# A change to a kernel

A Trainium2 kernel in raw Bass. Each change is traced through the code before it is run; then its result is given, and at the end why.

## The inputs

From the reference program:

~~~python
kernel_name = 'mk_decoder_postln_d1_seqx_r4_95dfd9'
~~~

The reference program's inputs, by name, type and shape:

~~~text
x: float32 [16, 256, 512]
ctx_2048: float32 [16, 256, 512]
L0_attn_Wq: float32 [512, 512]
L0_attn_Wk: float32 [512, 512]
L0_attn_Wv: float32 [512, 512]
L0_attn_Wo: float32 [512, 512]
L0_attn_bo: float32 [512]
L0_attn_lq1: float32 [16]
L0_attn_lq2: float32 [16]
L0_attn_lk1: float32 [16]
L0_attn_lk2: float32 [16]
L0_xattn_decay: float32 [1, 16, 1]
L0_ffn_W_fc: float32 [2048, 512]
L0_ffn_W_proj: float32 [512, 2048]
~~~

## The kernel

This version passes the check below. Parts that the changes do not touch are left out, as marked.

~~~python
import itertools
from contextlib import ExitStack
import concourse.bass as bass
from concourse import mybir
import numpy as np
F32 = mybir.dt.float32
F32R = mybir.dt.float32r
BF16 = mybir.dt.bfloat16
I32 = mybir.dt.int32
ALU = mybir.AluOpType
ACT = mybir.ActivationFunctionType
AX = mybir.AxisListType.X
P = 128
B, S, D = 16, 256, 512
T = B * S
SB = 512
NSB = T // SB
TT = SB // P
KC = D // P
H = 16
HD = D // H
QD = HD // 2
LANES = P // H
G = SB // LANES
HID = 2048
HC = HID // P
WGROUP = 64
FMAX = float(np.finfo(np.float32).max)
FEPS = float(np.finfo(np.float32).eps)
LN_EPS = 1e-5
LAM_INIT = 0.8 - 0.6 * float(np.exp(-0.3 * 12))
QSCALE = float(QD) ** -0.5
# ... lines 33 to 40 stand in the diff
    return (t % 4) * 2 + t // 4
def later(i):
    return not (isinstance(i, int) and i == 0)
def program(nc, x_in, xt_in, ctx_in, w_qkvo, bo, lq1, lq2, lk1, lk2, decay, fc_in, proj_in, out):
    x_t = x_in.rearrange("b s d -> (b s) d").rearrange("(i t p) d -> i p t d", i=NSB, p=P)
    out_t = out.rearrange("b s d -> (b s) d").rearrange("(i t p) d -> i p t d", i=NSB, p=P)
    q_scr = nc.dram_tensor("q_scr", [NSB, D, SB], F32, kind="Internal").ap()
    k_scr = nc.dram_tensor("k_scr", [NSB, LANES, D, G], F32, kind="Internal").ap()
    v_scr = nc.dram_tensor("v_scr", [NSB, LANES, D, G], F32, kind="Internal").ap()
    o_scr = nc.dram_tensor("o_scr", [NSB, LANES, D, G], F32, kind="Internal").ap()
    wo_scr = nc.dram_tensor("wo_scr", [2, P, KC, D], F32, kind="Internal").ap()
    d_scr = nc.dram_tensor("d_scr", [P, 4, G // 4 * H], F32, kind="Internal").ap()
    w1_scr = nc.dram_tensor("w1_scr", [NSB, P, 2 * D], F32, kind="Internal").ap()
    w2_scr = nc.dram_tensor("w2_scr", [NSB, P, 2 * D], F32, kind="Internal").ap()
    with ExitStack() as stack:
        def sem(name):
            return stack.enter_context(nc.semaphore(name))
# ... lines 58 to 63 left out
                spot[r] = region[r]
        def sb(r, name, shape, dt):
            size = int(np.prod(shape[1:])) * (2 if dt == BF16 else 4)
            where = spot[r]
            spot[r] += (size + 31) // 32 * 32
            return nc.alloc_sbuf_tensor_at(name, shape, dt, offset=where)
        ident = sb("s", "ident", [P, P], F32)
        ones = sb("s", "ones", [P, 1], F32)
        lvec = sb("s", "lvec", [P, 4, QD], F32)
        lprod = sb("s", "lprod", [P, 2, QD], F32)
        lsum = sb("s", "lsum", [P, 2], F32)
        lexp = sb("s", "lexp", [P, 2], F32)
        lam = sb("s", "lam", [P, 1], F32)
        row_max = sb("s", "row_max", [P, 2, G // 2], F32)
        row_sum = sb("s", "row_sum", [P, 2, G // 2], F32)
# ... lines 79 to 94 stand in the diff
        ln_x = sb("s", "ln_x", [P, TT], F32)
        ln_rs = sb("s", "ln_rs", [P, TT], F32)
        h_ms = sb("s", "h_ms", [P, TT], F32)
        h_rs = sb("s", "h_rs", [P, TT], F32)
        dec = sb("s", "dec", [P, KC], F32)
        wh = sb("x", "wh", [P, 3, KC, D], F32R)
        wl = sb("x", "wl", [P, 3, KC, D], F32R)
        xth = sb("x", "xth", [P, 2, KC, SB], F32R)
        spot_x = spot["x"]
        x_raw = sb("x", "x_raw", [P, 2, KC, SB], F32)
        spot["x"] = spot_x
        xtl = sb("x", "xtl", [P, 2, KC, SB], F32R)
        f_sb = sb("x", "f_sb", [P, 3, SB], F32)
        w_in = sb("x", "w_in", [P, 2 * D], F32)
        qbd = sb("y", "qbd", [P, LANES, H, G], F32)
        dbd = sb("z", "dbd", [P, LANES, G, H], F32)
        k2 = sb("c", "k2", [P, 2 * H, G], F32)
        v2 = sb("c", "v2", [P, HD, G], F32)
# ... lines 113 to 116 left out
        o_sb = sb("c", "o_sb", [P, HD, G], F32)
# ... lines 118 to 136 left out
        dbd_q = sb("x", "dbd_q", [P, LANES, G // 4, H], F32)
# ... lines 138 to 140 left out
        vo = sb("x", "vo", [P, HD, G], F32)
        xb = sb("x", "xb", [P, TT, D], F32)
        bob = sb("x", "bob", [P, D], F32)
        cx = sb("x", "cx", [P, KC, SB], F32)
        x2n = sb("x", "x2n", [P, TT, D], F32)
# ... lines 146 to 156 left out
        res = sb("c", "res", [P, TT, D], F32)
# ... lines 158 to 162 left out
        ps_t = stack.enter_context(nc.psum_tensor("ps_t", [P, 512], F32))
        id_set = sem("id_set")
        const_ok = sem("const_ok")
# ... lines 166 to 168 left out
        zeroed = sem("zeroed")
        passed = sem("passed")
        xa_ld = sem("xa_ld")
        wq_part = [sem(f"wq_part{k}") for k in range(KC - 1)]
        x_part = [sem(f"x_part{k}") for k in range(KC - 1)]
        xt_hi, xt_lo = sem("xt_hi"), sem("xt_lo")
        f_ps, f_ev = sem("f_ps"), sem("f_ev")
        f_wr = [sem(f"f_wr{n}") for n in range(3)]
        qbd_ld = sem("qbd_ld")
        k2_ld, v2_ld, dbd_ld = sem("k2_ld"), sem("v2_ld"), sem("dbd_ld")
        d_tr, o_wr = sem("d_tr"), sem("o_wr")
        d_wr, dbd_q_ld = sem("d_wr"), sem("dbd_q_ld")
        s_ps = sem("s_ps")
        s_neg, s_y, s_add, s_max, s_cap = (sem(n) for n in ("s_neg", "s_y", "s_add", "s_max", "s_cap"))
        s_sub, s_exp, s_sum = sem("s_sub"), sem("s_exp"), sem("s_sum")
        s_inv, s_p1, s_p2, s_diff = sem("s_inv"), sem("s_p1"), sem("s_p2"), sem("s_diff")
        av_ps = sem("av_ps")
# ... lines 186 to 191 stand in the diff
        wt_b, wt_sg = sem("wt_b"), sem("wt_sg")
        wt_ps = sem("wt_ps")
        wt_gs, wt_pn = sem("wt_gs"), sem("wt_pn")
        wt_md, wt_qs = sem("wt_md"), sem("wt_qs")
        wt_wr = sem("wt_wr")
        wo_ld, bo_ld, dec_ld = (sem(n) for n in ("wo_ld", "bo_ld", "dec_ld"))
        w1_ld = [sem(f"w1_ld{n}") for n in range(2)]
        w2_ld = [sem(f"w2_ld{n}") for n in range(2)]
        ot_ld, xb_ld, cx_ld = sem("ot_ld"), sem("xb_ld"), sem("cx_ld")
        ot_hi, ot_lo = sem("ot_hi"), sem("ot_lo")
        xb_bias = sem("xb_bias")
        cx_sq = sem("cx_sq")
        scanned = sem("scanned")
        rs_ps = sem("rs_ps")
        op_ps = sem("op_ps")
        y_done, y_st = sem("y_done"), sem("y_st")
        n_step = sem("n_step")
        x1_done = sem("x1_done")
        z_done, z_cap, z_st = sem("z_done"), sem("z_cap"), sem("z_st")
        x2_done = sem("x2_done")
        x2_cp = sem("x2_cp")
        xx_ps, xx_hi, xx_lo = sem("xx_ps"), sem("xx_hi"), sem("xx_lo")
        f1_ps = sem("f1_ps")
        r_done, h_done, hh_done, hl_done = sem("r_done"), sem("h_done"), sem("hh_done"), sem("hl_done")
        hq_done, ha_done = sem("hq_done"), sem("ha_done")
        f2_ps = sem("f2_ps")
        f2_ev = sem("f2_ev")
        f2_tile = sem("f2_tile")
        ms_ps = sem("ms_ps")
        m_step = sem("m_step")
        o1_done, o1_st = sem("o1_done"), sem("o1_st")
# ... lines 223 to 244 stand in the diff
        AT_SUMS = (4, 5, 10, 10)
        LATE = NSB - 1
        def is_late(i):
            return isinstance(i, int) and i == LATE
        def mix_bank(i, c):
            return ps_t[:] if is_late(i) else ps_o[:]
        def o_tile(i):
            return vo if is_late(i) else o_sb
        def o_squares(i):
            return late_sq if is_late(i) else o_sq
        def o_chunk(i, c):
            return o_tile(i)[:].rearrange("p e (j g) -> p e j g", j=4)[:, :, :, 4 * c:4 * (c + 1)]
        def sums_bank(u, r):
            return ps_o[:] if u and r else ps_t[:]
        def half(r):
            return slice(r * D, (r + 1) * D)
        def proj_bank(i, t):
            return ps_o[:] if later(i) else (ps_f[:, 0, :], ps_f[:, 1, :], ps_t[:], ps_o[:])[t]
        def scan_bank(i, t):
            return ps_o[:] if t % 2 else ps_t[:]
        def x2_bank(i, t):
            return ps_o[:] if t % 2 else ps_t[:]
# ... lines 267 to 293 left out
        def _(sp):
# ... lines 295 to 299 left out
            def hold(*waits):
                for n, (signal, value) in enumerate(waits):
                    if n and not isinstance(value, int):
                        sp.sem_inc(passed, 1)
                    sp.wait_ge(signal, value)
# ... lines 305 to 315 left out
            def v2_load(i):
                hold(*([(av_ps, at(i, 16, 0))] if later(i) else []),
                     *f_written(i, (9, 10, 11)))
                for t in range(LANES):
                    at_t = H * (2 * (t % 4) + t // 4)
                    sp.dma_start(v2[at_t:at_t + H, :, :],
                                 v_scr[i, t].rearrange("(h e) g -> h e g", e=HD)).then_inc(v2_ld, 16)
            def first_half_load(i):
                hold(*([(s_ps, at(i, 16, 0))] if later(i) else [(zeroed, 2)]),
# ... lines 325 to 330 left out
            def dbd_load(i, lanes=range(LANES)):
                hold((d_tr, i + 1))
# ... lines 333 to 335 left out
            def o_write(i):
                hold((o_done, at(i, 4, 4)))
                sp.dma_start(o_scr[i].rearrange("t (a e) g -> (t a) e g", e=HD), o_tile(i)[:]).then_inc(o_wr, 16)
            def late_spill():
                sp.wait_ge(d_tr, LATE + 1)
                sp.dma_start(d_scr[:].rearrange("p c n -> p (c n)"),
                             late_dt[:].rearrange("p g h -> p (g h)")).then_inc(d_wr, 16)
                sp.wait_ge(d_wr, 16)
                hold(*f_written(LATE, (9, 10, 11)))
                for t in range(LANES):
                    at_t = H * (2 * (t % 4) + t // 4)
                    sp.dma_start(vo[at_t:at_t + H, :, :],
                                 v_scr[LATE, t].rearrange("(h e) g -> h e g", e=HD)).then_inc(v2_ld, 16)
            def dbd_q_load(c):
                if c == 0:
                    sp.wait_ge(zeroed, 3)
                else:
                    sp.wait_ge(av_ps, at(LATE, 16, 4 * c))
                for t in range(LANES):
                    sp.dma_start(dbd_q[H * t:H * (t + 1), t, :, :].rearrange("p g h -> p (g h)"),
# ... lines 356 to 427 left out
            sp.dma_start(xb[:], x_t[0]).then_inc(xb_ld, 16)
# ... lines 429 to 441 left out
            hold((x2_done, TT))
            sp.dma_start(xb[:], x_t[1]).then_inc(xb_ld, 16)
            def body_b(i, prep, fin):
# ... lines 445 to 450 left out
                if prep:
                    hold((op_ps, at(i, TT, 2 * TT)), (o_wr, at(i, 16, 48)))
                    ot_load(i + 2)
                if fin:
                    hold((o2_done, at(i, TT, 0)))
                    sp.dma_start(out_t[i - 1], res[:]).then_inc(out_wr, 16)
                if prep:
                    hold((rs_ps, at(i, TT, 2 * TT)))
                    cx_load(i + 2)
                    hold((x2_done, at(i, TT, 2 * TT)))
                    sp.dma_start(xb[:], x_t[i + 2]).then_inc(xb_ld, 16)
                if i == 2:
                    dbd_q_load(1)
                if i == 4:
                    o_write(LATE)
# ... lines 466 to 470 left out
            for t in (0, 2):
                hold((o2_done, at(NSB - 1, TT, t + 2)))
                sp.dma_start(out_t[NSB - 1][:, t:t + 2, :], res[:, t:t + 2, :]).then_inc(out_wr, 16)
            sp.wait_ge(out_wr, 16 * (NSB + 1))
        @block.tensor
        def _(pe):
            pe.wait_ge(id_set, 2)
            def project(i, n, par):
# ... lines 479 to 483 left out
                for k in range(KC):
                    if n % 4 == 0 and not later(i):
                        pe.wait_ge(wtr_lo, n + k + 1)
                    for w, xx in ((wh, xth), (wh, xtl), (wl, xth)):
                        last = nc.tensor.matmul(ps_f[:, n % 2, :], w[:, n // 4, k, cols], xx[:, par, k, :],
                                                start=(k == 0 and xx is xth and w is wh),
                                                stop=(k == KC - 1 and w is wl))
                last.then_inc(f_ps, 1)
            def scores(i, c, first, end):
                if first == 0:
# ... lines 494 to 499 left out
                for n in range(first, end):
# ... lines 501 to 508 left out
            def mix(i, c, first, end):
                if first == 0:
# ... lines 511 to 516 left out
                for n in range(first, end):
                    gq, jj = n // 4, n % 4
                    b8, b7 = jj // 2, jj % 2
                    last = nc.tensor.matmul(mix_bank(i, c)[32 * jj:32 * (jj + 1), gq * P:(gq + 1) * P],
                                            v2[:, :, jj * 16 + 4 * c + gq],
                                            dbd[:, :, (4 * c + gq) * 4 + b7 * 2 + b8, :],
                                            start=True, stop=True)
                    if gq == 3:
                        last.then_inc(av_ps, 1)
            def late_mix(i, c):
                pe.wait_ge(dbd_q_ld, 128 * (c + 1))
                if c == 0:
                    pe.wait_ge(v2_ld, at(LATE, 128, 128))
                if c == 0:
                    pe.wait_ge(z_done, at(i + 1, TT, TT - 1))
# ... lines 532 to 538 stand in the diff
                    last = nc.tensor.matmul(mix_bank(LATE, c)[32 * jj:32 * (jj + 1), gq * P:(gq + 1) * P],
                                            vo[:, :, jj * 16 + 4 * c + gq],
                                            dbd_q[:, :, gq * 4 + b7 * 2 + b8, :],
                                            start=True, stop=True)
                    if gq == 3:
                        last.then_inc(av_ps, 1)
            def w_sums(i, u, r):
                pe.wait_ge(wt_b, at(i, 2, u + 1))
                if u and r:
                    if later(i) and not (isinstance(i, int) and i == 1):
                        pe.wait_ge(av_cp, at(i - 1, 4, 0))
                elif u or r or later(i):
                    pe.wait_ge(wt_gs, at(i, 4, 2 * u + r))
                if not later(i):
                    pe.wait_ge(const_ok, 5)
                nc.tensor.matmul(sums_bank(u, r), blk[:], w_b[:, half(r)], start=True, stop=True).then_inc(wt_ps, 1)
            def project_first():
                for k in range(KC):
                    pe.wait_ge(wtr_lo, k + 1)
                    pe.wait_ge(xt_lo, k + 1)
                    for n in range(2):
                        for w, xx in ((wh, xth), (wh, xtl), (wl, xth)):
                            last = nc.tensor.matmul(ps_f[:, n, :], w[:, 0, k, n * P:(n + 1) * P], xx[:, 0, k, :],
                                                    start=(k == 0 and xx is xth and w is wh),
                                                    stop=(k == KC - 1 and w is wl))
# ... lines 564 to 579 left out
            def out_project(i, t, beside=None):
# ... lines 581 to 595 left out
                for k in range(KC):
                    for a, w in ((oth, woh), (oth, wol), (otl, woh)):
                        last = nc.tensor.matmul(proj_bank(i, t), a[:, k, rows], w[:, k, :],
                                                start=(k == 0 and w is woh and a is oth),
                                                stop=(k == KC - 1 and a is otl))
# ... lines 601 to 617 left out
            def x2_transpose(i, t):
                bank = x2_bank(i, t)
                pe.wait_ge(x2_done, at(i, TT, TT))
# ... lines 621 to 627 left out
                for k in range(KC):
                    last = nc.tensor.transpose(bank[:, k * P:(k + 1) * P], x2n[:, t, k * P:(k + 1) * P], ident[:])
                last.then_inc(xx_ps, 1)
            def up(i, j):
# ... lines 632 to 638 left out
                for k in range(KC):
                    for xx in (x2h, x2l):
                        last = nc.tensor.matmul(ps_f[:, j % 2, :], w1[:, j // 2, k, (j % 2) * P:(j % 2 + 1) * P], xx[:, k, :],
                                                start=(k == 0 and xx is x2h), stop=(k == KC - 1 and xx is x2l))
                last.then_inc(f1_ps, 1)
            def down(i, j):
# ... lines 645 to 652 left out
                for t in range(TT):
                    for a in (hh, hl):
                        last = nc.tensor.matmul(ps_s[:, t, :], a[:, j % 4, t * P:(t + 1) * P], w2[:, j, :],
                                                start=(j == 0 and a is hh), stop=(j == HC - 1 and a is hl))
                last.then_inc(f2_ps, 1)
            def down_last():
                i = NSB - 1
                for t in range(TT):
                    if t == TT - 1:
                        mean_square(i)
                    for j in range(HC - LAG, HC):
                        if t == 0:
                            pe.wait_ge(hh_done, at(i, HC, j + 1))
                            pe.wait_ge(hl_done, at(i, HC, j + 1))
                        for a in (hh, hl):
                            last = nc.tensor.matmul(ps_s[:, t, :], a[:, j % 4, t * P:(t + 1) * P], w2[:, j, :],
                                                    start=False, stop=(j == HC - 1 and a is hl))
                    last.then_inc(f2_tile, 1)
            def mean_square(i):
                if not later(i):
# ... lines 673 to 679 stand in the diff
                last.then_inc(ms_ps, 1)
            scores(NSB - 1, 0, 0, FULL)
            scores(NSB - 1, 1, 0, FULL)
            mix(NSB - 2, 0, 0, G // 4)
            mix(NSB - 2, 1, 0, G // 4)
            mix(NSB - 2, 2, 0, G // 4)
            scores(NSB - 1, 2, 0, FULL)
            mix(NSB - 2, 3, 0, G // 4)
            for t in range(TT):
                out_project(0, t)
            scores(NSB - 1, 3, 0, FULL)
            for t in range(TT):
                scan_transpose(0, t)
            for t in range(TT):
                x2_transpose(0, t)
            def body_b(i, prep, fin, ahead):
                for j in range(HC):
                    up(i, j)
                    if j == 0 and fin:
                        mean_square(i - 1)
                    if prep and j == HC - 2:
                        if i == 2:
                            pe.wait_ge(av_cp, at(LATE, 4, 1))
# ... lines 703 to 708 left out
                    if prep:
                        if j in AT_PROJ:
                            out_project(i + 1, AT_PROJ.index(j))
                        if j in AT_SCAN:
                            if i in (3, 4) and j == AT_SCAN[0]:
                                pe.wait_ge(av_cp, at(LATE, 4, i))
                            scan_transpose(i + 1, AT_SCAN.index(j))
                if not prep:
# ... lines 717 to 724 left out
        def _(act):
            def w_upper(m, k):
# ... lines 727 to 730 left out
                nc.scalar.activation(weight_part(m, k, wh, 0), weight_raw(m)[:, k, :], ACT.Copy,
                                     scale=QSCALE if m == 0 else 1.0).then_inc(wtr_hi, 1)
# ... lines 733 to 764 left out
            def mixed(i, c):
# ... lines 766 to 768 left out
                nc.scalar.activation(o_squares(i)[:].rearrange("p (j g e) -> p j g e", j=4, e=HD),
# ... lines 770 to 846 left out
            act.wait_ge(d_tr, NSB - 1)
# ... lines 848 to 859 left out
            def body_b(i, prep, fin, ahead):
                for j in range(HC):
                    if prep and j == HC - 1:
# ... lines 863 to 866 left out
                    if prep and j == HC - 1:
                        x2_upper(i + 1, 2)
                        x2_upper(i + 1, 3)
                    if not prep or j != HC - 2:
                        hidden_square(i, j)
                    if prep:
# ... lines 873 to 878 left out
                    if not later(i) and j in LATE_EXP:
                        exps(LATE, LATE_EXP[j])
                    if (i, j - 1) in LATE_MIX:
                        mixed(LATE, LATE_MIX[i, j - 1])
                    if j == (6 if later(i) else 9):
                        act.wait_ge(x2_done, at(i, TT, TT))
                        if fin:
# ... lines 886 to 888 left out
                        nc.scalar.activation(x2c[:], x2n[:], ACT.Copy).then_inc(x2_cp, 1)
                if prep:
                    act.wait_ge(f2_ps, at(i, HC, HC))
                if fin:
# ... lines 893 to 895 left out
                for t in range(TT):
                    if not prep:
                        act.wait_ge(f2_tile, t + 1)
                    nc.scalar.activation(res[:, t, :], ps_s[:, t, :], ACT.Copy).then_inc(f2_ev, 1)
            phase_b(act, body_b)
        @block.vector
        def _(v):
            def w_lower(m, k):
                v.wait_ge(wtr_hi, 4 * m + k + 1)
                nc.vector.scalar_tensor_tensor(out=weight_part(m, k, wl, 1), in0=weight_raw(m)[:, k, :],
                                               scalar=QSCALE if m == 0 else 1.0,
                                               in1=weight_part(m, k, wh, 0).bitcast(F32), op0=ALU.mult,
                                               op1=ALU.subtract).then_inc(wtr_lo, 1)
            def x_lower(i, par, k):
                v.wait_ge(xt_hi, at(i, KC, k + 1))
                nc.vector.tensor_tensor(xtl[:, par, k, :], x_raw[:, par, k, :],
                                        xth[:, par, k, :].bitcast(F32), ALU.subtract).then_inc(xt_lo, 1)
# ... lines 913 to 918 left out
            def lam_make():
                v.wait_ge(lam_ld, 64)
                lv = lvec[:].rearrange("p (a b) n -> p a b n", b=2)
                nc.vector.tensor_tensor(lprod[:], lv[:, :, 0, :], lv[:, :, 1, :], ALU.mult).then_inc(lam_step, 1)
                v.wait_ge(lam_step, 1)
                nc.vector.tensor_reduce(out=lsum[:], in_=lprod[:], op=ALU.add, axis=AX).then_inc(lam_step, 1)
                v.wait_ge(lam_exp, 1)
                nc.vector.tensor_tensor(lam[:], lexp[:, 0:1], lexp[:, 1:2], ALU.subtract).then_inc(lam_step, 1)
                v.wait_ge(lam_step, 3)
                nc.vector.tensor_scalar(lam[:], lam[:], LAM_INIT, None, ALU.add).then_inc(lam_step, 1)
                v.wait_ge(lam_step, 4)
            def soft_first(i, c):
# ... lines 931 to 939 left out
                nc.vector.scalar_tensor_tensor(out=y, in0=st[:], scalar=0.0, in1=y, op0=ALU.max,
                                               op1=ALU.add).then_inc(s_add, 1)
# ... lines 942 to 946 left out
                nc.vector.scalar_tensor_tensor(out=y, in0=y, scalar=FMAX,
                                               in1=mx.unsqueeze(2).to_broadcast([P, G // 2, 2 * H]),
                                               op0=ALU.min, op1=ALU.subtract).then_inc(s_sub, 1)
            def soft_second(i, c):
# ... lines 951 to 954 left out
                nc.vector.tensor_reduce(out=row_sum[:, c % 2, :], in_=sc[:, c % 2, :, :], op=ALU.add,
# ... lines 956 to 962 left out
                if s == 0:
                    nc.vector.tensor_tensor(p1[:, groups, :], kept, inv.unsqueeze(2).to_broadcast([P, G // 2, H]),
                                            ALU.mult).then_inc(s_p1, 1)
                    v.wait_ge(s_p1, at(i, 2, c + 1))
                    return
                nc.vector.scalar_tensor_tensor(out=st[:, :, 0:H], in0=kept, scalar=lam[:],
                                               in1=inv.unsqueeze(2).to_broadcast([P, G // 2, H]),
                                               op0=ALU.mult, op1=ALU.mult).then_inc(s_p2, 1)
                v.wait_ge(s_p2, at(i, 2, gh + 1))
                nc.vector.tensor_tensor(p1[:, groups, :], p1[:, groups, :], st[:, :, 0:H],
                                        ALU.subtract).then_inc(s_diff, 1)
                v.wait_ge(s_diff, at(i, 2, gh + 1))
            def late_turn(c):
                v.wait_ge(s_ps, at(LATE, 16, 4 * (c + 1)))
# ... lines 977 to 979 left out
            def late_clean(c):
                y = late[:, c, :, :]
                if c == 0:
                    v.wait_ge(s_y, at(LATE, 4, 4))
                    v.wait_ge(wt_qs, 4 * NSB)
                nc.vector.tensor_scalar(late_neg[:], y, 0.0, -FMAX, ALU.min, ALU.max).then_inc(s_neg, 1)
                v.wait_ge(s_neg, at(LATE, 4, c + 1))
                nc.vector.scalar_tensor_tensor(out=y, in0=y, scalar=0.0, in1=late_neg[:], op0=ALU.max,
                                               op1=ALU.add).then_inc(s_add, 1)
            def late_shift(c):
                y = late[:, c, :, :]
                mx = row_max[:, c % 2, :]
                v.wait_ge(s_add, at(LATE, 4, c + 1))
                nc.vector.tensor_reduce(out=mx, in_=y, op=ALU.max, axis=AX).then_inc(s_max, 1)
                v.wait_ge(s_max, at(LATE, 4, c + 1))
                nc.vector.tensor_scalar(mx, mx, FMAX, None, ALU.min).then_inc(s_cap, 1)
                v.wait_ge(s_cap, at(LATE, 4, c + 1))
                nc.vector.scalar_tensor_tensor(out=y, in0=y, scalar=FMAX,
                                               in1=mx.unsqueeze(2).to_broadcast([P, G // 2, 2 * H]),
                                               op0=ALU.min, op1=ALU.subtract).then_inc(s_sub, 1)
            def late_second(c):
                n, s, gh = LATE_ORDER.index(c), c // 2, c % 2
                inv = row_inv[:, c % 2, :]
                v.wait_ge(s_exp, at(LATE, 4, c + 1))
                nc.vector.tensor_reduce(out=row_sum[:, c % 2, :], in_=late[:, c, :, :], op=ALU.add,
                                        axis=AX).then_inc(s_sum, 1)
                v.wait_ge(s_sum, at(LATE, 4, n + 1))
                nc.vector.reciprocal(inv, row_sum[:, c % 2, :]).then_inc(s_inv, 1)
                v.wait_ge(s_inv, at(LATE, 4, n + 1))
                kept = late[:, c, :, s * H:(s + 1) * H]
                if s == 0:
                    nc.vector.tensor_tensor(kept, kept, inv.unsqueeze(2).to_broadcast([P, G // 2, H]),
                                            ALU.mult).then_inc(s_p1, 1)
                    return
                nc.vector.scalar_tensor_tensor(out=kept, in0=kept, scalar=lam[:],
                                               in1=inv.unsqueeze(2).to_broadcast([P, G // 2, H]),
                                               op0=ALU.mult, op1=ALU.mult).then_inc(s_p2, 1)
                v.wait_ge(s_p1, at(LATE, 2, gh + 1))
                v.wait_ge(s_p2, at(LATE, 2, gh + 1))
                first = late[:, gh, :, 0:H]
                nc.vector.tensor_tensor(first, first, kept, ALU.subtract).then_inc(s_diff, 1)
            def late_diff_turn():
                v.wait_ge(s_diff, at(LATE, 2, 2))
# ... lines 1023 to 1026 left out
                last.then_inc(d_tr, 1)
            def diff_turn(i):
# ... lines 1029 to 1031 left out
                nc.vector.transpose(dt[:].rearrange("p (n m) a -> p n m a", m=2),
                                    p1[:].rearrange("p g h -> p (g h)").rearrange("p (n m a) -> p n m a", m=2, a=H)
                                    ).then_inc(d_tr, 1)
            def mixed_turn(i, c):
                v.wait_ge(av_ps, at(i, 16, 4 * (c + 1)))
                if c == 0 and later(i):
                    v.wait_ge(o_wr, at(i, 16, 0))
                nc.vector.transpose(o_chunk(i, c).rearrange("p e j g -> p g j e"),
                                    mix_bank(i, c).rearrange("p (g j e) -> p g j e", g=4, j=4)).then_inc(av_cp, 1)
            def square_sum(i, c):
                v.wait_ge(av_sq, at(i, 4, c + 1))
                nc.vector.tensor_reduce(out=o_ms[:].rearrange("p (j g) -> p j g", j=4)[:, :, 4 * c:4 * (c + 1)],
                                        in_=o_squares(i)[:].rearrange("p (j g e) -> p j g e", j=4, e=HD), op=ALU.add,
                                        axis=AX).then_inc(o_red, 1)
            def rms_seed(i):
# ... lines 1047 to 1056 stand in the diff
                v.wait_ge(wt_ps, at(i, 4, done))
                if u or later(i):
                    v.wait_ge(wt_qs, at(i, 4, 2 * u + r - 1))
                nc.vector.tensor_scalar(gscale[:, half(r)], sums_bank(u, r), 1.0 / WGROUP, 1e-8, ALU.mult,
                                        ALU.max).then_inc(wt_gs, 1)
                v.wait_ge(wt_gs, at(i, 4, done))
                nc.vector.scalar_tensor_tensor(out=w_b[:, half(r)], in0=gscale[:, half(r)], scalar=257.0 / 512.0,
                                               in1=w_b[:, half(r)], op0=ALU.mult, op1=ALU.is_lt).then_inc(wt_pn, 1)
            def body(i, par, do_2, do_1):
                if do_1:
                    soft_first(i - 1, 0)
                    soft_first(i - 1, 1)
                if do_2:
                    mixed_turn(i - 2, 0)
                if do_1:
# ... lines 1072 to 1100 left out
                    soft_second(i - 1, 3)
                    diff_turn(i - 1)
                w_signs(i, 1, 1)
                if not later(i):
                    lam_make()
            phase_a(v, body)
            def out_lower(i):
                v.wait_ge(ot_ld, at(i, 64, 64))
                v.wait_ge(ot_hi, i + 1)
                if later(i):
                    v.wait_ge(op_ps, at(i, TT, 0))
                nc.vector.tensor_tensor(otl[:], ot[:], oth[:].bitcast(F32), ALU.subtract).then_inc(ot_lo, 1)
            def add_projection(i, t):
                v.wait_ge(op_ps, at(i, TT, t + 1))
                v.wait_ge(xb_bias, at(i, TT, t + 1))
# ... lines 1116 to 1139 stand in the diff
            def scan(i, chunks):
                for k in chunks:
                    v.wait_ge(cx_sq, at(i, TT, k + 1))
                    for b in range(SB // S):
                        piece = cx[:, k, b * S:(b + 1) * S]
                        nc.vector.tensor_tensor_scan(out=piece, data0=dec[:, k:k + 1].to_broadcast([P, S]),
                                                     data1=piece, initial=0.0, op0=ALU.mult,
                                                     op1=ALU.add).then_inc(scanned, 1)
            def add_scan(i, t):
                v.wait_ge(rs_ps, at(i, TT, t + 1))
                if t == 0:
                    v.wait_ge(x1_done, at(i, TT, TT))
                nc.vector.scalar_tensor_tensor(out=xb[:, t, :], in0=scan_bank(i, t), scalar=1.0, in1=xb[:, t, :],
                                               op0=ALU.add, op1=ALU.mult).then_inc(z_done, 1)
                v.wait_ge(z_done, at(i, TT, t + 1))
                nc.vector.tensor_scalar(xb[:, t, :], xb[:, t, :], SCAN_CLAMP, -SCAN_CLAMP, ALU.min,
                                        ALU.max).then_inc(z_cap, 1)
                v.wait_ge(z_cap, at(i, TT, t + 1))
                nc.vector.bn_stats(stats[:, t, :], xb[:, t, :]).then_inc(z_st, 1)
# ... lines 1159 to 1165 stand in the diff
                v.wait_ge(xx_hi, at(i, TT, t + 1))
                cols = slice(t * P, (t + 1) * P)
                nc.vector.tensor_tensor(x2l[:, :, cols], x2_bank(i, t).rearrange("p (k t) -> p k t", k=KC),
                                        x2h[:, :, cols].bitcast(F32), ALU.subtract).then_inc(xx_lo, 1)
            def hidden_lower(i, j):
                v.wait_ge(hh_done, at(i, HC, j + 1))
                v.wait_ge(h_done, at(i, HC, j + 1))
                if j >= 4 or later(i):
                    v.wait_ge(f2_ps, at(i, HC, j - 3))
                nc.vector.tensor_tensor(hl[:, j % 4, :], h_sb[:, j % 4, :], hh[:, j % 4, :].bitcast(F32),
                                        ALU.subtract).then_inc(hl_done, 1)
            def hidden_sum(i, j):
                v.wait_ge(hq_done, at(i, HC, j + 1))
                if j == 1:
                    if later(i):
                        v.wait_ge(ms_ps, i)
                else:
                    v.wait_ge(ha_done, at(i, HC - 1, j - 1))
# ... lines 1184 to 1210 stand in the diff
            mixed_turn(NSB - 2, 1)
            square_sum(NSB - 2, 0)
            mixed_turn(NSB - 2, 2)
            square_sum(NSB - 2, 1)
            out_lower(0)
            late_turn(2)
            mixed_turn(NSB - 2, 3)
            square_sum(NSB - 2, 2)
            square_sum(NSB - 2, 3)
            rms_seed(NSB - 2)
            add_projection(0, 0)
            add_projection(0, 1)
            v.wait_ge(dec_ld, 64)
            scan(0, range(2))
            add_projection(0, 2)
# ... lines 1226 to 1234 left out
            def body_b(i, prep, fin, ahead):
# ... lines 1236 to 1239 left out
                for j in range(HC):
                    if prep and j == HC - 1:
# ... lines 1242 to 1246 left out
                    if fin:
                        if j == 0:
                            hidden_rms(i - 1)
                    if prep and j in AT_PROJ:
                        add_projection(i + 1, AT_PROJ.index(j))
                    if fin:
# ... lines 1253 to 1257 left out
                    if prep:
# ... lines 1259 to 1277 left out
                    if (i, j) in LATE_MIX:
                        mixed_turn(LATE, LATE_MIX[i, j])
                    if (i, j - 2) in LATE_MIX:
                        square_sum(LATE, LATE_MIX[i, j - 2])
                    if (i, j) == (4, 4):
                        rms_seed(LATE)
                if prep:
                    x2_lower(i + 1, 2)
                    x2_lower(i + 1, 3)
                hidden_sum(i, HC - 1)
            phase_b(v, body_b)
            hidden_rms(NSB - 1)
            for t in range(TT):
                add_hidden(NSB - 1, t)
            out_norm(NSB - 1)
        @block.gpsimd
        def _(pool):
            nc.gpsimd.memset(ident[:], 0.0).then_inc(id_set, 1)
            pool.wait_ge(id_set, 1)
# ... lines 1297 to 1303 stand in the diff
                group = slice(r * WGROUP, (r + 1) * WGROUP)
                nc.gpsimd.memset(blk[group, group], 1.0).then_inc(const_ok, 1)
                pool.wait_ge(const_ok, 4 + r)
# ... lines 1307 to 1324 stand in the diff
                        pool.wait_ge(*windows[part])
                    rows = slice(HD // 4 * part, HD // 4 * (part + 1))
                    nc.gpsimd.tensor_tensor(o_tile(i)[:, rows, :], o_tile(i)[:, rows, :],
                                            o_rs[:].unsqueeze(1).to_broadcast([P, HD // 4, G]), ALU.mult).then_inc(o_done, 1)
            def w_ternary(i, u):
                pool.wait_ge(wt_sg, at(i, 2, u + 1))
                for r in range(2):
                    done = 2 * u + r + 1
                    pool.wait_ge(wt_gs, at(i, 4, done))
                    nc.gpsimd.tensor_tensor(w_in[:, half(r)], w_in[:, half(r)], gscale[:, half(r)],
                                            ALU.mult).then_inc(wt_md, 1)
                    pool.wait_ge(wt_md, at(i, 4, done))
                    pool.wait_ge(wt_pn, at(i, 4, done))
                    nc.gpsimd.tensor_tensor(w_in[:, half(r)], w_in[:, half(r)], w_b[:, half(r)],
                                            ALU.mult).then_inc(wt_qs, 1)
            def body(i, par, do_2, do_1):
                w_ternary(i, 0)
                if do_2:
                    o_scale(i - 2, (s_sub, at(i - 1, 4, 3)), (s_sub, at(i - 1, 4, 3)), (s_add, at(i - 1, 4, 4)),
                            (s_add, at(i - 1, 4, 4)))
                w_ternary(i, 1)
            phase_a(pool, body)
            def add_bias(i, t):
# ... lines 1348 to 1368 stand in the diff
def head_columns(w, order):
    return w.T.reshape(D, H, QD, 2).transpose(0, *order).reshape(D, D)
def layouts(inputs):
    qkvo = np.stack([head_columns(inputs["L0_attn_Wq"], (3, 2, 1)), head_columns(inputs["L0_attn_Wk"], (2, 3, 1)),
                     inputs["L0_attn_Wv"].T, inputs["L0_attn_Wo"].T])
    arrays = {name: inputs[name] for name in INPUTS}
    arrays["x_turned"] = turned(inputs["x"])
    arrays["ctx_turned"] = turned(inputs["ctx_2048"])
    arrays["qkvo"] = qkvo.reshape(4, KC, P, D).transpose(0, 2, 1, 3)
    arrays["fc_turned"] = inputs["L0_ffn_W_fc"].reshape(NSB, 2 * P, KC, P).transpose(0, 3, 2, 1)
    arrays["proj_turned"] = inputs["L0_ffn_W_proj"].reshape(D, NSB, 2, P).transpose(1, 3, 2, 0)
    return {name: np.ascontiguousarray(a) for name, a in arrays.items()}
def kernel(**inputs):
    import concourse.bacc as bacc
    from concourse.bass_utils import run_bass_kernel_spmd
# ... lines 1384 to 1392 left out
~~~

## The check

Each version is built for the chip and then run in the instruction-level simulator with its race detector on. The run must end, and the outputs must be finite and agree with the reference within bounds. A version can fail by a data race, a semaphore race, a deadlock, NaN or inf, wrong values, a read of memory that it has not written, or a refusal by the build. The simulator fills memory that was never written with NaN and refuses most reads of bytes that still belong to an earlier tile. The race detector takes semaphore waits and drains, with what follows from them, as order. Queue order serves between TensorE's matmuls and transposes, except in the row-tile case below; on another engine it does not order a compute instruction's write after an earlier compute instruction's read, whatever the distance. It also counts as data races, when nothing orders them, two engines on one PSUM bank and 32-partition quadrant, reads included; two matmuls from different row tiles of one tiling mode into one bank and quadrant; and two Pool instructions in which different Q7 cores both read or both write the same 16 partitions, the cores being counted from each operand's start partition. A wait on an engine's compute instruction covers its earlier compute instructions. Most reads of SBUF or PSUM bytes last written under another tensor's name are refused, padding included.

## Change 1, to the kernel above

~~~diff
--- before.py
+++ after.py
@@ -33,8 +33,6 @@
 SCAN_SCALE = 2.0 ** -20
 SCAN_CLAMP = 2.0 ** 59
 SCAN_VAR_MAX = FMAX / D * SCAN_SCALE ** 2
-RSQRT_MAGIC = 1597463007.0
-RSQRT_STEPS = 10
 def at(i, per, k):
     return i * per + k
 def lane_slot(t):
@@ -79,16 +77,12 @@
         row_inv = sb("s", "row_inv", [P, 2, G // 2], F32)
         o_ms = sb("s", "o_ms", [P, G], F32)
         o_rs = sb("s", "o_rs", [P, G], F32)
-        nt1 = sb("s", "nt1", [P, TT], F32)
-        nt2 = sb("s", "nt2", [P, TT], F32)
         blk = sb("s", "blk", [P, P], BF16)
         spot_s = spot["s"]
         gscale = sb("s", "gscale", [P, 2 * D], BF16)
         spot["s"] = spot_s
         late_sq = sb("s", "late_sq", [P, SB], F32)
-        three_halves = sb("s", "three_halves", [P, G], F32)
-        pt1 = sb("s", "pt1", [P, G], F32)
-        pt2 = sb("s", "pt2", [P, G], F32)
+        neg_half = sb("s", "neg_half", [P, G], F32)
         stats = sb("s", "stats", [P, TT, 6], F32)
         o_stats = sb("s", "o_stats", [P, TT, 6], F32)
         moments = sb("s", "moments", [P, TT, 2], F32)
@@ -186,6 +180,7 @@
         av_cp, av_sq = sem("av_cp"), sem("av_sq")
         o_red = sem("o_red")
         o_seed, o_root = sem("o_seed"), sem("o_root")
+        n_root, m_root, m2_root = sem("n_root"), sem("m_root"), sem("m2_root")
         o_done = sem("o_done")
         o_rdy = sem("o_rdy")
         wt_ld = sem("wt_ld")
@@ -223,22 +218,11 @@
         m2_step = sem("m2_step")
         o2_done = sem("o2_done")
         out_wr = sem("out_wr")
-        O_ROOT = 12
-        HALF_UNIT = 0.5 / (1.0 - LAM_INIT) ** 2
-        HALF_MAGIC = RSQRT_MAGIC - 2.0 ** 22
-        N_STEPS_LN = 2 + RSQRT_STEPS
-        N_STEPS = 3 + RSQRT_STEPS
-        M_STEPS = 1 + RSQRT_STEPS
+        O_UNIT = 1.0 / (1.0 - LAM_INIT) ** 2
         def weight_part(m, k, w, part):
             return w[:, m, k, :] if m < 3 else (wo_hi, wo_lo)[part][:, k, :]
         def weight_raw(m):
             return w_raw[:, m, :, :] if m < 3 else wo_raw[:]
-        def rsqrt(step, y, x, t1, t2):
-            step(nc.vector.tensor_scalar(y.bitcast(I32), x.bitcast(I32), -0.5, RSQRT_MAGIC, ALU.mult, ALU.add))
-            for _ in range(3):
-                step(nc.vector.tensor_tensor(t1, y, y, ALU.mult))
-                step(nc.vector.scalar_tensor_tensor(out=t2, in0=t1, scalar=-0.5, in1=x, op0=ALU.mult, op1=ALU.mult))
-                step(nc.vector.scalar_tensor_tensor(out=y, in0=t2, scalar=1.5, in1=y, op0=ALU.add, op1=ALU.mult))
         FULL = G // 2
         AT_SCORES = (0, 1, 6, 8)
         AT_MIX = (3, 4, 5, 6)
@@ -532,7 +516,7 @@
                 elif c == 2:
                     pe.wait_ge(av_cp, at(LATE, 4, 2))
                 else:
-                    pe.wait_ge(m_step, at(i - 1, M_STEPS, 1))
+                    pe.wait_ge(m_step, i)
                 for n in range(G // 4):
                     gq, jj = n // 4, n % 4
                     b8, b7 = jj // 2, jj % 2
@@ -673,7 +657,7 @@
                     pe.wait_ge(const_ok, 2)
                 pe.wait_ge(ha_done, at(i, HC - 1, HC - 1))
                 if isinstance(i, int) and i == NSB - 1:
-                    pe.wait_ge(m_step, at(i, M_STEPS, 0))
+                    pe.wait_ge(m_step, i)
                 for t in range(TT):
                     last = nc.tensor.matmul(ps_t[:, t:t + 1], h_acc[:, t * P:(t + 1) * P], ones[:],
                                             start=True, stop=True)
@@ -1047,10 +1031,7 @@
                 v.wait_ge(o_red, at(i, 4, 4))
                 if later(i):
                     v.wait_ge(o_done, at(i, 4, 0))
-                nc.vector.tensor_scalar(o_ms[:], o_ms[:], HALF_UNIT / HD, HALF_UNIT * LN_EPS, ALU.mult,
-                                        ALU.add).then_inc(o_seed, 1)
-                v.wait_ge(o_seed, at(i, 2, 1))
-                nc.vector.tensor_scalar(o_rs[:].bitcast(I32), o_ms[:].bitcast(I32), -0.5, HALF_MAGIC, ALU.mult,
+                nc.vector.tensor_scalar(o_ms[:], o_ms[:], O_UNIT / HD, O_UNIT * LN_EPS, ALU.mult,
                                         ALU.add).then_inc(o_seed, 1)
             def w_signs(i, u, r):
                 done = 2 * u + r + 1
@@ -1116,24 +1097,21 @@
                 nc.vector.tensor_tensor(xb[:, t, :], proj_bank(i, t), xb[:, t, :], ALU.add).then_inc(y_done, 1)
                 v.wait_ge(y_done, at(i, TT, t + 1))
                 nc.vector.bn_stats(stats[:, t, :], xb[:, t, :]).then_inc(y_st, 1)
-            def norm(i, sem_, per, first, ready, src, dst, done, eps=LN_EPS, scale=None, var_max=None, parts=stats):
-                n = [first]
-                def step(ins):
-                    n[0] += 1
-                    ins.then_inc(sem_, 1)
-                    v.wait_ge(sem_, at(i, per, n[0]))
+            def norm(i, step, n, root, ready, src, dst, done, eps=LN_EPS, unit=None, var_max=None, parts=stats):
                 v.wait_ge(ready, at(i, TT, TT))
-                nc.vector.memset(ln_x[:], 0.0)
                 for t in range(TT):
                     ins = nc.vector.bn_aggr(moments[:, t, :], parts[:, t, :])
-                step(ins)
-                step(nc.vector.tensor_scalar(ln_x[:], moments[:, :, 1], eps, None, ALU.add))
-                rsqrt(step, ln_rs[:], ln_x[:], nt1[:], nt2[:])
-                if scale is not None:
-                    step(nc.vector.tensor_scalar(ln_rs[:], ln_rs[:], scale, None, ALU.mult))
+                ins.then_inc(step, 1)
+                v.wait_ge(step, n + 1)
+                nc.vector.tensor_scalar(ln_x[:], moments[:, :, 1], eps, None, ALU.add).then_inc(step, 1)
+                v.wait_ge(*root)
+                if unit is not None:
+                    nc.vector.tensor_scalar(ln_rs[:], ln_rs[:], unit, None, ALU.mult).then_inc(step, 1)
+                    v.wait_ge(step, n + 3)
                 if var_max is not None:
-                    step(nc.vector.scalar_tensor_tensor(out=ln_rs[:], in0=ln_x[:], scalar=var_max, in1=ln_rs[:],
-                                                        op0=ALU.is_le, op1=ALU.mult))
+                    nc.vector.scalar_tensor_tensor(out=ln_rs[:], in0=ln_x[:], scalar=var_max, in1=ln_rs[:],
+                                                   op0=ALU.is_le, op1=ALU.mult).then_inc(step, 1)
+                    v.wait_ge(step, n + 3)
                 for t in range(TT):
                     nc.vector.tensor_scalar(dst[:, t, :], src[:, t, :], moments[:, t, 0:1], ln_rs[:, t:t + 1],
                                             ALU.subtract, ALU.mult).then_inc(done, 1)
@@ -1159,7 +1137,7 @@
             def x2_norm(i):
                 if later(i):
                     v.wait_ge(x2_cp, i)
-                norm(i, n_step, 2 * N_STEPS, N_STEPS, z_st, xb, x2n, x2_done, eps=LN_EPS * SCAN_SCALE ** 2,
+                norm(i, n_step, at(i, 6, 3), (n_root, at(i, 2, 2)), z_st, xb, x2n, x2_done, eps=LN_EPS * SCAN_SCALE ** 2,
                      var_max=SCAN_VAR_MAX)
             def x2_lower(i, t):
                 v.wait_ge(xx_ps, at(i, TT, t + 1))
@@ -1184,27 +1162,21 @@
                 nc.vector.tensor_tensor(h_acc[:], h_sq[:, 0, :] if j == 1 else h_acc[:], h_sq[:, j % 2, :],
                                         ALU.add).then_inc(ha_done, 1)
             def hidden_rms(i):
-                n = [0]
-                def step(ins):
-                    n[0] += 1
-                    ins.then_inc(m_step, 1)
-                    v.wait_ge(m_step, at(i, M_STEPS, n[0]))
                 v.wait_ge(ms_ps, i + 1)
-                step(nc.vector.tensor_scalar(h_ms[:], ps_t[:, 0:TT], 1.0 / HID, FEPS, ALU.mult, ALU.add))
-                rsqrt(step, h_rs[:], h_ms[:], nt1[:], nt2[:])
-                assert n[0] == M_STEPS
+                nc.vector.tensor_scalar(h_ms[:], ps_t[:, 0:TT], 1.0 / HID, FEPS, ALU.mult, ALU.add).then_inc(m_step, 1)
             def add_hidden(i, t):
                 if t == 0:
                     v.wait_ge(x2_cp, i + 1)
+                    v.wait_ge(m_root, i + 1)
                 v.wait_ge(f2_ev, at(i, TT, t + 1))
                 nc.vector.scalar_tensor_tensor(out=res[:, t, :], in0=res[:, t, :], scalar=h_rs[:, t:t + 1],
                                                in1=x2c[:, t, :], op0=ALU.mult, op1=ALU.add).then_inc(o1_done, 1)
                 v.wait_ge(o1_done, at(i, TT, t + 1))
                 nc.vector.bn_stats(o_stats[:, t, :], res[:, t, :]).then_inc(o1_st, 1)
             def out_norm(i):
-                norm(i, m2_step, N_STEPS_LN, 0, o1_st, res, res, o2_done, parts=o_stats)
+                norm(i, m2_step, at(i, 2, 0), (m2_root, i + 1), o1_st, res, res, o2_done, parts=o_stats)
             def x1_norm(i):
-                norm(i, n_step, 2 * N_STEPS, 0, y_st, xb, xb, x1_done, scale=SCAN_SCALE)
+                norm(i, n_step, at(i, 6, 0), (n_root, at(i, 2, 1)), y_st, xb, xb, x1_done, unit=SCAN_SCALE)
             late_turn(0)
             late_turn(1)
             mixed_turn(NSB - 2, 0)
@@ -1297,7 +1269,7 @@
             nc.gpsimd.affine_select(out=ident[:], in_=ident[:], compare_op=ALU.not_equal, fill=1.0, base=0,
                                     pattern=[[-1, P]], channel_multiplier=1).then_inc(id_set, 1)
             nc.gpsimd.memset(ones[:], 1.0).then_inc(const_ok, 1)
-            nc.gpsimd.memset(three_halves[:], 1.5).then_inc(const_ok, 1)
+            nc.gpsimd.memset(neg_half[:], -0.5).then_inc(const_ok, 1)
             nc.gpsimd.memset(blk[:], 0.0).then_inc(const_ok, 1)
             pool.wait_ge(const_ok, 3)
             for r in range(2):
@@ -1307,18 +1279,9 @@
             nc.gpsimd.memset(qbd[:], 0.0).then_inc(zeroed, 1)
             nc.gpsimd.memset(dbd[:], 0.0).then_inc(zeroed, 1)
             def o_scale(i, *windows):
-                n = [0]
-                def step(ins):
-                    n[0] += 1
-                    ins.then_inc(o_root, 1)
-                    pool.wait_ge(o_root, at(i, O_ROOT, n[0]))
-                pool.wait_ge(o_seed, at(i, 2, 2))
-                for _ in range(3):
-                    step(nc.gpsimd.tensor_tensor(pt1[:], o_rs[:], o_rs[:], ALU.mult))
-                    step(nc.gpsimd.tensor_tensor(pt2[:], pt1[:], o_ms[:], ALU.mult))
-                    step(nc.gpsimd.tensor_tensor(pt2[:], three_halves[:], pt2[:], ALU.subtract))
-                    step(nc.gpsimd.tensor_tensor(o_rs[:], o_rs[:], pt2[:], ALU.mult))
-                assert n[0] == O_ROOT
+                pool.wait_ge(o_seed, i + 1)
+                nc.gpsimd.tensor_tensor(o_rs[:], o_ms[:], neg_half[:], ALU.pow).then_inc(o_root, 1)
+                pool.wait_ge(o_root, i + 1)
                 pool.wait_ge(av_cp, at(i, 4, 4))
                 for part in range(4):
                     if windows:
@@ -1348,21 +1311,46 @@
                 if t == 0:
                     pool.wait_ge(xb_ld, at(i, 16, 16))
                 nc.gpsimd.tensor_tensor(xb[:, t, :], xb[:, t, :], bob[:], ALU.add).then_inc(xb_bias, 1)
+            def late_clear():
+                pool.wait_ge(d_tr, LATE + 1)
+                pool.wait_ge(d_wr, 16)
+                nc.gpsimd.memset(dbd_q[:], 0.0).then_inc(zeroed, 1)
+            def root(done, value, x, y, signal):
+                pool.wait_ge(done, value)
+                nc.gpsimd.tensor_tensor(y[:], x[:], neg_half[:, 0:TT], ALU.pow).then_inc(signal, 1)
+            def x1_root(i):
+                root(n_step, at(i, 6, 2), ln_x, ln_rs, n_root)
+            def x2_root(i):
+                root(n_step, at(i, 6, 5), ln_x, ln_rs, n_root)
+            def hidden_root(i):
+                root(m_step, i + 1, h_ms, h_rs, m_root)
+            def out_root(i):
+                root(m2_step, at(i, 2, 2), ln_x, ln_rs, m2_root)
             pool.wait_ge(bo_ld, 16)
             for t in range(TT):
                 add_bias(0, t)
             o_scale(NSB - 2)
+            x1_root(0)
+            x2_root(0)
             def body_b(i, prep, fin, ahead):
                 if prep:
                     for t in range(TT):
                         add_bias(i + 1, t)
+                if fin:
+                    hidden_root(i - 1)
                 if i == 2:
-                    pool.wait_ge(d_tr, LATE + 1)
-                    pool.wait_ge(d_wr, 16)
-                    nc.gpsimd.memset(dbd_q[:], 0.0).then_inc(zeroed, 1)
+                    late_clear()
+                if fin:
+                    out_root(i - 1)
+                if prep:
+                    x1_root(i + 1)
                 if i == 4:
                     o_scale(LATE)
+                if prep:
+                    x2_root(i + 1)
             phase_b(pool, body_b)
+            hidden_root(NSB - 1)
+            out_root(NSB - 1)
 INPUTS = ["x", "L0_attn_bo", "L0_attn_lq1", "L0_attn_lq2", "L0_attn_lk1", "L0_attn_lk2", "L0_xattn_decay"]
 def turned(a):
     return a.reshape(NSB, SB, KC, P).transpose(0, 3, 2, 1)
~~~

### Trace

1. The hunks, in order.
- The constants `RSQRT_MAGIC` and `RSQRT_STEPS` go.
- In region "s", `nt1`, `nt2`, `three_halves`, `pt1`, `pt2` go and `neg_half` [128, 64] F32 comes.
- New semaphores are `n_root`, `m_root`, `m2_root`.
- `HALF_UNIT` and the step counts become `O_UNIT`, and the `rsqrt` helper goes.
- Two PE waits on `m_step` become `i`.
- `rms_seed` does one instruction and one `o_seed` increment.
- `norm`, `x1_norm`, `x2_norm`, `out_norm` and `hidden_rms` hand the root to Pool; the `ln_x` memset goes.
- `add_hidden` waits `m_root`.
- Pool sets `neg_half` to -0.5, shortens `o_scale`, and gains `x1_root`, `x2_root`, `hidden_root`, `out_root`, placed around `late_clear`.

2. Layout. Does the overlay of `gscale` reach into `neg_half`? `gscale` is 2*512 BF16 = 2048 bytes from `spot_s`. After the reset `late_sq` takes 512 F32 = 2048 bytes from the same place. `neg_half` starts exactly past it, so later `gscale` writes miss it. The region shrinks by 2*32 + 3*256 - 256 = 576 bytes. G is 512/8 = 64, so `neg_half` matches `o_ms`, and `neg_half[:, 0:TT]` matches `ln_x` [128, 4].

3. Who writes `neg_half` first? `memset(neg_half[:], -0.5)` is the second `const_ok` increment, as the old memset was, so the counts 3, 4+r and 5 stand. Pool itself runs `wait_ge(const_ok, 3)` before any root. Written and ordered.

4. Operand legality. Each root is a Pool `tensor_tensor` on SBUF F32 tensors starting at partition 0. `hidden_rms` still does the PSUM read on VectorE and puts `h_ms` in SBUF, so Pool never touches PSUM, which it has no port for. Whether `ALU.pow` is accepted there the Trainium skill does not say; it gives no ban either. This remains a small risk.

5. Arithmetic of `o_scale`. The old form held x/2 with x = (ms/HD + eps)/(1-LAM)^2 and iterated y(1.5 - y*y*x/2), giving x^-0.5. Now `o_ms` = `O_UNIT`*(sum/HD + eps) = x and pow gives x^-0.5. Same value. For `x1_norm` the multiply by `unit` remains, and for `x2_norm` the mask `is_le SCAN_VAR_MAX` remains. The inputs are a variance plus a positive eps; the `x2_norm` eps is 1e-5*2^-40, about 9e-18, normal in fp32. Positive bases give finite roots.

6. `n_step` counts by hand. For i = 0, `x1_norm` has n = 0: the last bn_aggr gives 1 and is waited; the eps add gives 2; `x1_root(0)` waits 2, raises `n_root` to 1; VectorE waits `n_root` 1; the unit multiply gives 3 and is waited. `x2_norm` has n = 3: 4, 5, the root waits 5 and raises `n_root` to 2, the mask gives 6 = n+3. For i = 3: 18 to 21 with `n_root` 7, then 22, 23, 24 with 8. For i = 7: 42 to 45 and 48, `n_root` 15 and 16. `out_norm` has n = 2i: 2i+1, 2i+2, `m2_root` i+1. All agree.

7. Can another increment meet one of these waits? `n_step` is raised by VectorE only, and it cannot pass 6i+2 before `n_root` 2i+1. The Pool increments alternate with it. `m_step` i+1 comes once per `hidden_rms`; the next follows `add_hidden`, which waits `m_root`. No early meeting.

8. Is `ln_rs` overwritten by Pool while an earlier norm still reads it? The reads are VectorE `tensor_scalar(dst, src, moments, ln_rs[:, t:t+1])`. The next root waits for the eps add, a later VectorE instruction, and a wait on an engine's compute instruction covers its earlier compute instructions. Ordered. `ln_x`, read by Pool, is rewritten by VectorE only after its wait on that root; the mask's own read of `ln_x` is covered by `wait_ge(step, n + 3)`.

9. The memset of `ln_x` is gone. Is any of it read unwritten? The eps add writes all four columns before the root, and its source `moments[:, :, 1]` comes from four bn_aggr, the last one waited, which covers the others.

10. What did the removed `m_step` waits cover? `moments` is rewritten by bn_aggr. In `x2_norm`, `add_scan` at t 0 waits `x1_done` in full. In `out_norm`, the `o1_st` wait is on a VectorE bn_stats issued after the preceding norm's reads. For `x1_norm` after `out_norm`, the `y_st` wait is the one there was; nothing between those two was removed. `h_acc` is guarded by `wait_ge(ms_ps, i)`, `hl` by `f2_ps`.

11. `ps_t` after `hidden_rms`. `late_mix` at c 3 waits `m_step` >= i, which means `hidden_rms(i-1)` finished. The last `mean_square` waits 7, which is `hidden_rms(6)`. These equal the old at(i-1, M, 1) and at(i, M, 0) in meaning. The scan's bank wait is in left-out lines; any VectorE signal issued after `hidden_rms` covers that read.

12. `h_ms` and `h_rs`. `hidden_rms(i)` rewrites `h_ms` after VectorE has waited `m_root` i in `add_hidden(i-1)`. Pool rewrites `h_rs` after `m_step` i+1, a VectorE instruction behind the previous `add_hidden` reads. Both closed.

13. `o_ms` and `o_rs`. Pool's pow reads `o_ms`; the next reduce into it follows `mixed_turn(i, 0)`, which waits `o_wr` 16*i, and that DMA held `o_done`. `o_rs` is rewritten after `o_seed` i+1; `rms_seed` waits `o_done` 4*i, so earlier multiplies are finished. VectorE no longer writes `o_rs`, and the single `o_seed` increment matches `i + 1`.

14. Pool as a new link: can its queue order lock? The prologue runs `o_scale(NSB-2)`, `x1_root(0)`, `x2_root(0)`; VectorE runs `rms_seed(NSB-2)` before the first norm. In body i Pool goes bias, `hidden_root(i-1)`, `late_clear` at 2, `out_root(i-1)`, `x1_root(i+1)`, `o_scale(LATE)` at 4, `x2_root(i+1)`. `add_bias(i+1)` needs x of i+1, which SP loads in body i-1 after `x2_done` of i. `hidden_rms(i-1)` sits at j 0.

15. Body 4: `rms_seed(LATE)` is at j 4. If `x1_norm(5)` came before it, `x1_root(5)` still precedes `o_scale`; if after, the seed is already there. `x2_norm(5)` needs `o_scale(LATE)`, called with no windows, so only `o_seed` and `av_cp` matter. No cycle. `late_clear` needs `late_diff_turn` no later than VectorE's `out_norm(1)` wait; its call, and that of `out_norm` against `x1_norm`, is left out. The printed `if fin:` block precedes the `if prep:` block, which fits Pool's order.

16. Ends. Body 0 has no fin; body 7 has no prep and serves `hidden_root(6)`, `out_root(6)`. The tail serves `hidden_root(7)`, `out_root(7)`, matching VectorE's tail. Every root has one waiter.

17. Weighing. No printed line gives a fault. The riskiest new access is Pool's write of `ln_rs` beside VectorE's scalar reads, closed by `root(n_step, at(i, 6, 2), ...)` and its siblings. The remaining doubts are the acceptance of `ALU.pow` and the unseen order of the VectorE body. The forecast is a pass.

Verdict before the run: it passes the check (chance of passing: 84 in 100).

### Result

The version passed the check.

## Why change 1 passed

A near version deadlocked:

~~~text
DeadlockException: Deadlock detected!
simulate(): machine quiescent with 6 timeline(s) still parked — deadlock:
  Core 0: PL waits for DVE, DVE waits for ACT, ACT waits for SP, SP waits for PL.
  The program has branches, so an instruction said to be still to come may never run.
  Core 0: PL is stuck at I-12517 (TensorTensor, kernel.py:1316): n_step (Sem188) is 21 and must be >= 23. DVE I-10986 (BNStatsAggregate, kernel.py:1103) would add 1, but comes 11 instructions after I-10970, where DVE is stuck; 26 more instructions would add to it.
[cut]
~~~

From that version to this one:

~~~diff
--- before.py
+++ after.py
@@ -1312,4 +1312,8 @@
                     pool.wait_ge(xb_ld, at(i, 16, 16))
                 nc.gpsimd.tensor_tensor(xb[:, t, :], xb[:, t, :], bob[:], ALU.add).then_inc(xb_bias, 1)
+            def late_clear():
+                pool.wait_ge(d_tr, LATE + 1)
+                pool.wait_ge(d_wr, 16)
+                nc.gpsimd.memset(dbd_q[:], 0.0).then_inc(zeroed, 1)
             def root(done, value, x, y, signal):
                 pool.wait_ge(done, value)
@@ -1335,14 +1339,14 @@
                 if fin:
                     hidden_root(i - 1)
+                if i == 2:
+                    late_clear()
+                if fin:
                     out_root(i - 1)
                 if prep:
                     x1_root(i + 1)
-                    x2_root(i + 1)
-                if i == 2:
-                    pool.wait_ge(d_tr, LATE + 1)
-                    pool.wait_ge(d_wr, 16)
-                    nc.gpsimd.memset(dbd_q[:], 0.0).then_inc(zeroed, 1)
                 if i == 4:
                     o_scale(LATE)
+                if prep:
+                    x2_root(i + 1)
             phase_b(pool, body_b)
             hidden_root(NSB - 1)
~~~

The easiest place to break is Pool's queue. The change puts Pool between each norm's eps add and its last pass, while that queue also holds the one memset of `dbd_q` that lets SP continue. SP's `dbd_q_load` does `sp.wait_ge(zeroed, 3)` for `c == 0`; the third `zeroed` increment is in `late_clear`. In body 2 `late_clear()` runs before `out_root(1)`, `x1_root(3)` and `x2_root(3)`. It needs only `d_tr` and `d_wr`, so SP is freed before Pool parks on `n_step`.

The near version had `x2_root(i + 1)` ahead of that memset. Its message has Pool stuck with `n_step` at 21, needing 23. For block 3, `x1_norm` ends at 21 and `x2_root(3)` waits `at(3, 6, 5)` = 23, so Pool sat in body 2 with the memset still behind it. SP waits for PL, likely on `zeroed`; ACT waits for SP, likely for a load behind it; DVE waits for ACT, 11 instructions before the BNStatsAggregate I-10986 that would raise `n_step`.

The old kernel had no such loop, since VectorE computed these roots itself and Pool's queue held no wait on `n_step` ahead of the memset. The deciding rule is from the code and the message: a wait parks everything behind it on that engine's queue.

The trace in hindsight. The forecast was right. Steps 6 to 13 closed the counts and the buffers shared by Pool and VectorE, and step 14 set out Pool's order with `late_clear` at 2 ahead of the later roots. The trace never followed SP's `sp.wait_ge(zeroed, 3)` to the memset, so it did not see why `late_clear` must precede `x2_root(3)`, and step 17 ranked the `ln_rs` write as riskiest. Step 15 rested on left-out VectorE calls, and steps 11 and 16 leaned on unprinted scan waits and on `phase_b`. The result settles, in this check, that `ALU.pow` on Pool is accepted and that the unseen VectorE order locks nothing; it settles nothing about the chip.

To carry over. When work moves onto an engine whose queue also releases another engine, list every signal queued behind each new wait and follow who needs it, through loads and other engines, back to that wait's producer.
